# A change to a kernel

A Trainium2 kernel in raw Bass. Each change is traced through the code before it is run; then its result is given, and at the end why.

## The kernel

This version passes the check below. Parts that the changes do not touch are left out, as marked.

~~~python
from contextlib import ExitStack
import concourse.bass as bass
from concourse import mybir
F32 = mybir.dt.float32
F32R = mybir.dt.float32r
I32 = mybir.dt.int32
ALU = mybir.AluOpType
ACT = mybir.ActivationFunctionType
AX = mybir.AxisListType
P = 128
GROUP = 5
WIDE = 2
QUAD = 4
RING0 = 5
PERIOD = 25
NODES_PER = 4
DRAIN0 = 12
BEAT0 = 12
WIN = 32
NODE_TILE = 125
EVEN = 112
EPS = 1e-5
SPILLED = (1, 3, 5, 7, 9)
SPILL_UNITS = ((0, 1), (2, 3), (4, 5), (), ())
PRE_BANKS = (0, 1, 2, 0, 1, 2, 0, 1, 2, 1)
def build(nc, x, xT, src, dst, etype, edge_T, edge_spilled_T, basis, comp, loop_w, bias0,
          W1, b1, W2, b2, Wg, bg, gamma, beta, out):
    N, D = x.shape
    G = src.shape[0]
    TILES = G * GROUP
    DE = edge_T.shape[0]
    NB, NR = basis.shape[0], comp.shape[0]
    C = D // P
    NT = N // NODE_TILE
    PAIRS = G // 2
    QUADS = G // QUAD
    PER = QUAD * GROUP // WIDE
    CHUNKS = -(-TILES // WIDE)
    NWIN = 2 * QUAD * -(-N // (2 * QUAD * WIN))
    STEPS = NWIN // QUAD
    NPAD = NWIN * WIN
# ... lines 42 to 53 left out
    with ctx:
        def sb(name, shape, dt=F32):
            return ctx.enter_context(nc.sbuf_tensor(name, shape, dt))
        def sem(name):
            return ctx.enter_context(nc.semaphore(name))
        bank = [ctx.enter_context(nc.psum_tensor(f"bank{i}", [P, 512], F32)) for i in range(8)]
        ident = sb("ident", [P, P])
# ... lines 61 to 83 left out
        w2 = sb("w2", [P, C, D])
        w2_hi = sb("w2_hi", [P, C, D], F32R)
        w2_lo = sb("w2_lo", [P, C, D], F32R)
        b2_bc = sb("b2_bc", [P, D])
        gamma_bc = sb("gamma_bc", [P, D])
        beta_bc = sb("beta_bc", [P, D])
        sumT1 = sb("sumT1", [P, C, NPAD])
        xT_s = sb("xT_s", [P, C, NODE_TILE])
        stats = sb("stats", [P, 6])
        mv = sb("mv", [P, 2])
        std = sb("std", [P, 1])
        rstd = sb("rstd", [P, 1])
# ... lines 96 to 101 stand in the diff
                return ctx0.enter_context(nc.sbuf_tensor(name, shape, dt))
            sumT0 = sb0("sumT0", [P, KB, NPAD])
            x_rows = sb0("x_rows", [P, RING0 * GROUP, D])
            hot = sb0("hot", [P, GROUP, WIN])
# ... lines 106 to 114 left out
            whot = sb0("whot", [P, 3, GROUP, NB, WIN])
            stage = sb0("stage", [P, KB, NODE_TILE])
            table_s = sb0("table_s", [P, 2 * D])
            x1T = sb0("x1T", [P, C, NODE_TILE])
            e0_f = sb0("e0_f", [DE, 2, WIDE * P])
            e0_r = sb0("e0_r", [P, 2, WIDE * P], F32R)
# ... lines 121 to 143 stand in the diff
        pool_zeroed, floats_ready, iota_ready, rel_ready = (
            sem("pool_zeroed"), sem("floats_ready"), sem("iota_ready"), sem("rel_ready"))
        ext_ready, ext_turned, ext2_ready, span_ready, wide_ready, plan_wide, widest_ready, plan_ready = (
            sem("ext_ready"), sem("ext_turned"), sem("ext2_ready"), sem("span_ready"), sem("wide_ready"),
            sem("plan_wide"), sem("widest_ready"), sem("plan_ready"))
        sums_zero, comp_turned, split_w, w_hi = sem("sums_zero"), sem("comp_turned"), sem("split_w"), sem("w_hi")
        src0_in = [sem(f"src0_in{q}") for q in range(RING0)]
        x_in = [sem(f"x_in{q}") for q in range(RING0)]
        x_last = [sem(f"x_last{q}") for q in range(RING0)]
        x_used = sem("x_used")
        type_hot_ready, comp_prod_ready, comp_e_ready = (
            sem("type_hot_ready"), sem("comp_prod_ready"), sem("comp_e_ready"))
        hot0_ready, whot_ready, sum0_ready, sum0_added, layer0_summed = (
            sem("hot0_ready"), sem("whot_ready"), sem("sum0_ready"), sem("sum0_added"), sem("layer0_summed"))
        late_ready, late_max_ready, late_flag_ready = sem("late_ready"), sem("late_max_ready"), sem("late_flag_ready")
        xT_in = sem("xT_in")
        staged, mixed, stats_ready, var_ready, std_ready, rstd_ready = (
            sem("staged"), sem("mixed"), sem("stats_ready"), sem("var_ready"), sem("std_ready"), sem("rstd_ready"))
        x1_ready, x1_turned, x1T_ready = sem("x1_ready"), sem("x1_turned"), sem("x1T_ready")
        table_mm, table_ready = sem("table_mm"), sem("table_ready")
        sum1_begun, table_out, xb_ready, xb_out = sem("sum1_begun"), sem("table_out"), sem("xb_ready"), sem("xb_out")
        src1_in = [sem(f"src1_in{q}") for q in range(QUAD)]
        edge_in = [sem(f"edge_in{q}") for q in range(2)]
        edge_hi, edge_split = sem("edge_hi"), sem("edge_split")
        row_in = [sem(f"row_in{q}") for q in range(QUAD * GROUP)]
        z_ready, pre_ready, gate_ready, turned = (
            sem("z_ready"), sem("pre_ready"), sem("gate_ready"), sem("turned"))
        hi_ready, lo_ready, core_ready, msg_ready = (
            sem("hi_ready"), sem("lo_ready"), sem("core_ready"), sem("msg_ready"))
# ... lines 173 to 181 stand in the diff
        e0_in, e0_hi, e0_split = [sem(f"e0_in{q}") for q in range(2)], sem("e0_hi"), sem("e0_split")
        z0_ready, z0_kept, z0_out = sem("z0_ready"), sem("z0_kept"), [sem(f"z0_out{q}") for q in range(2)]
        z_in = [sem(f"z_in{j}") for j in range(len(SPILLED))]
        passed = sem("passed")
        out_done = sem("out_done")
        def static(v):
            return isinstance(v, int)
# ... lines 189 to 210 left out
        def node0_at(u, i, lag):
            v = u - lag
            if v < 0:
                v, i = v + PERIOD, i - 1
            if v % RING0 or v == 0:
                return None
            n = NODES_PER * i + v // RING0 - 2
            return None if static(n) and not 0 <= n < NT else n
# ... lines 219 to 241 left out
        def beat_at(k, beat, when):
            if beat is None or k != when % PER:
                return None
            beat = beat - when // PER
            return beat if not static(beat) or 0 <= beat < QUADS - BEAT0 else None
# ... lines 247 to 251 left out
        def chunk_of(tile):
            return tile // WIDE
# ... lines 254 to 260 left out
        def quad_at(k, i, lag):
            if not (at := chunk_at(k, i, lag)):
                return None
            if at[1] == PER - 1:
                return at[2], QUAD
            if static(at[0]) and at[0] == CHUNKS - 1:
                return at[2], G % QUAD
            return None
# ... lines 269 to 275 left out
        def banks_of(u, ten):
            if static(u) and u >= PER * SPILLED_QUADS:
                return ten % 2, 3 - ten % 2
            return PRE_BANKS[ten], None if ten in SPILLED else 3
        def last_use(u, ten, which):
            b = banks_of(u, ten)[which]
            for back in range(1, PER):
                if static(u) and u < back:
                    return None
                if b in banks_of(u - back, (ten - back) % PER):
                    return back, banks_of(u - back, (ten - back) % PER)[0] == b
        def width_of(u):
            return TILES - WIDE * u if static(u) and u == CHUNKS - 1 else WIDE
        def row_slots(u, ten):
            return ten * WIDE, slice(ten * WIDE, ten * WIDE + width_of(u))
# ... lines 291 to 297 stand in the diff
            return bank[banks_of(u, ten)[0]][:, :].rearrange("p (c e) -> p c e", c=C)[:, :, 0:width_of(u) * P]
        def by_edge(first, u, ten):
            return bank[first][:, 0:width_of(u) * D].rearrange("p (j d) -> p j d", d=D)
        def settle(eng):
            eng.sem_inc(passed, 1)
        def nodes(n):
            return bass.ds(n * NODE_TILE, NODE_TILE)
# ... lines 305 to 386 left out
        def _(pool):
# ... lines 388 to 390 left out
            pool.affine_select(out=ident[:, :], in_=ident[:, :], compare_op=ALU.not_equal, fill=1.0,
                               base=0, pattern=[[-1, P]], channel_multiplier=1).then_inc(ident_set, 1)
# ... lines 393 to 418 left out
        def _(act):
# ... lines 420 to 447 left out
            T = NODE_TILE
# ... lines 449 to 505 left out
            def split_hi(four, it):
                g, q = QUAD * it + four, four % 2
                act.wait_ge(edge_in[q], 16 * (2 * it + four // 2 + 1))
                if not (static(g) and g < 2):
                    act.wait_ge(z_ready, PER * it + chunk_of((four - 1) * GROUP - 1) + 1)
                act.activation(edge_r[0:DE, q, :], edge_f[:, q, :], ACT.Copy).then_inc(edge_hi, 1)
            act.activation(unused[:, :], zero[:, :], ACT.Sigmoid)
            split_hi(0, 0)
            split_hi(1, 0)
            def stage_sums(beat):
                if not (static(beat) and beat == 0):
                    act.wait_ge(sum_turned, beat)
                act.activation(f_sum[:, :, :], sumT1[:, :, nodes(beat)], ACT.Copy).then_inc(sum_staged, 1)
            def deviation(beat):
                halves = halves_of(beat)
                if halves.start == 0:
                    act.wait_ge(fvar_ready[0], beat + 1)
                if halves.stop == 2:
# ... lines 524 to 544 stand in the diff
                    if not (static(s) and s == 0):
                        act.wait_ge(sum1_turned, s)
                    act.activation(sum_rows[0:wide, :], bank[6][0:wide, 0:D], ACT.Copy).then_inc(sum1_kept, 1)
                def tick(k, i, beat):
                    if at := chunk_at(k, i, 0):
                        u, ten, _ = at
                        act.wait_ge(turned, u + 1)
                        if not (static(u) and u < 2):
# ... lines 553 to 561 stand in the diff
                        gates = rows[:, row_slots(u, ten)[1], D:2 * D]
                        act.activation(gates, gates, ACT.Sigmoid).then_inc(gate_ready, 1)
                        if static(u) and u == 0:
                            act.wait_ge(core_open, 2)
                        if not (static(u) and u < 2):
                            act.wait_ge(msg_ready, u - 1)
                        act.activation(by_edge(4 + ten % 2, u, ten), b2_bc[:, :].rearrange("p (o d) -> p o d", o=1).to_broadcast(
                            [P, width_of(u), D]), ACT.Copy).then_inc(core_seeded, 1)
# ... lines 570 to 572 left out
                    if windows > 1 and (at := group_at(k, i, 2, GROUP - 1)):
                        g = at[0]
                        settle(act)
                        if static(g) and g == 0:
                            keep(0, P)
                        with act.Fori(1 if static(g) and g == 0 else 0, STEPS) as w:
                            keep(g * STEPS + w, P)
                    if windows == 1:
# ... lines 581 to 607 stand in the diff
                layer1(NWIN)
        @block.tensor
        def _(pe):
            pe.wait_ge(ident_set, 1)
            pe.wait_ge(ext_ready, 2)
            for s in range(2):
                pe.transpose(bank[s][0:G, 0:P], ext[:, s, 0:G], ident[:, :]).then_inc(ext_turned, 1)
            pe.wait_ge(wide_ready, 2)
            for s in range(2):
                pe.matmul(bank[2 + s][:, 0:G], ext_wide[0:G, s, :], ident[0:G, 0:G]).then_inc(plan_wide, 1)
            pe.wait_ge(plan_ready, 2)
            widest = pe.value_load(span_i[0:1, 0:1], min_val=0, max_val=N)
            T = NODE_TILE
# ... lines 621 to 632 left out
            def mix_sums(n, half, in_place=False):
# ... lines 634 to 638 left out
                for k in range(half * KB // 2, (half + 1) * KB // 2):
                    sums = sumT0[:, k, nodes(n)] if in_place else stage[:, k, :]
                    last = pe.matmul(bank[0][0:T, 0:D], sums, basis_sb[:, k, :], start=False,
# ... lines 642 to 648 left out
            def turn_x1(n):
# ... lines 650 to 652 left out
                for c in range(C):
                    last = pe.transpose(bank[1][:, c * T:(c + 1) * T], x1_s[0:T, c * P:(c + 1) * P], ident[0:T, 0:T])
                last.then_inc(x1_turned, 1)
            def table(n):
                pe.wait_ge(x1T_ready, n + 1)
                if not (static(n) and n == 0):
                    pe.wait_ge(table_ready, n)
                for c in range(C):
                    last = pe.matmul(bank[2][0:T, :], x1T[:, c, :], wx[:, c, :], start=(c == 0), stop=(c == C - 1))
                last.then_inc(table_mm, 1)
            def spilled_gates(s, half):
# ... lines 664 to 668 left out
                for j in range(WIDE):
                    lhs = e0_r[:, half, j * P:(j + 1) * P]
                    to = bank[3 + half][:, j * D:(j + 1) * D]
                    pe.matmul(to, lhs, we_hi[:, D:2 * D], start=True, stop=False)
                    last = pe.matmul(to, lhs, we_lo[:, D:2 * D], start=False, stop=True)
                last.then_inc(z0_ready, 1)
            def layer0(windows):
                def step(q, slot, s, first, i):
# ... lines 677 to 679 left out
                    for j in range(GROUP):
                        if j == GROUP - 1 and i is not None:
                            pe.wait_ge(x_last[q], 16 * (i + 1))
                        for c in range(C):
                            last = pe.matmul(bank[5 + slot][:, c * NB * WIN:(c + 1) * NB * WIN],
# ... lines 685 to 688 left out
                def group(q, g, i):
# ... lines 690 to 694 left out
                    first = static(g) and g == 0
# ... lines 696 to 732 left out
                if windows == 1:
# ... lines 734 to 738 left out
                        whole(n)
            with pe.If(widest < WIN):
                layer0(1)
# ... lines 742 to 754 stand in the diff
                    pe.wait_ge(hot1_ready, hots)
                    if not (static(s) and s == 0):
                        pe.wait_ge(sum1_kept, s)
                    for j in range(GROUP):
                        for four in range(groups):
                            last = pe.matmul(bank[6][four * WIN:(four + 1) * WIN, 0:D], hot1[:, four, j, :],
                                             msg[:, first_msg(four) + j, :], start=(j == 0), stop=(j == GROUP - 1))
                    last.then_inc(sum1_ready, 1)
                def turn(s, wide):
                    pe.wait_ge(sum1_kept, s + 1)
                    if not (static(s) and s == 0):
                        pe.wait_ge(sum1_added, QUAD * s)
                    settle(pe)
                    for c in range(C):
# ... lines 769 to 774 stand in the diff
                    if at := group_at(k, i, lag, 0):
                        pe.wait_ge(edge_split, at[0] + 1)
                    mine = banks_of(u, ten)
                    for which in range(1 if spilled(u, ten) else 2):
                        if last := last_use(u, ten, which):
                            pe.wait_ge(lo_ready if last[1] else pre_ready, u - last[0] + 1)
# ... lines 781 to 783 left out
                    for c in range(C):
                        for part in (we_hi, we_lo):
                            last = pe.matmul(bank[mine[0]][:, c * 2 * P:(c * 2 + width) * P],
                                             part[:, c * P:(c + 1) * P], edges,
                                             start=(c == 0 and part is we_hi), stop=False, skip_group_check=True)
                    for j in range(0 if spilled(u, ten) else width):
                        lhs = pair[:, (at + j) * P:(at + j + 1) * P]
                        to = bank[mine[1]][:, j * D:(j + 1) * D]
                        pe.matmul(to, lhs, we_hi[:, D:2 * D], start=True, stop=False)
                        last = pe.matmul(to, lhs, we_lo[:, D:2 * D], start=False, stop=True)
                    last.then_inc(z_ready, 1)
                def turn_rows(u, ten, it):
                    at, _ = row_slots(u, ten)
                    width = width_of(u)
                    for j in range(width):
                        pe.wait_ge(row_in[at + j], row_count(ten, it))
                        for c in range(C):
                            to = (c * 2 + j) * P
                            last = pe.matmul(bank[banks_of(u, ten)[0]][:, to:to + P], rows[:, at + j, c * P:(c + 1) * P],
                                             ident[:, :], is_transpose=True, start=False,
                                             stop=(j == width - 1 and c == C - 1), skip_group_check=True)
                    last.then_inc(turned, 1)
                def second_product(u, ten):
                    pe.wait_ge(lo_ready, u + 1)
                    pe.wait_ge(core_seeded, u + 1)
                    for j in range(width_of(u)):
                        to = bank[4 + ten % 2][:, j * D:(j + 1) * D]
                        for c in range(C):
                            hi = h_hi[:, ten % 2, c, j * P:(j + 1) * P]
                            lo = h_lo[:, ten % 2, c, j * P:(j + 1) * P]
                            pe.matmul(to, hi, w2_hi[:, c, :], start=False, stop=False, skip_group_check=True)
                            pe.matmul(to, hi, w2_lo[:, c, :], start=False, stop=False, skip_group_check=True)
                            last = pe.matmul(to, lo, w2_hi[:, c, :], start=False, stop=(c == C - 1),
                                             skip_group_check=True)
                    last.then_inc(core_ready, 1)
                def tick(k, i, beat):
                    if at := chunk_at(k, i, 0):
                        turn_rows(*at)
                    if chunk_at(k, i, -1):
# ... lines 823 to 852 stand in the diff
                    pe.matmul(bank[4 + b][:, :], we_hi[:, 0:P], we_hi[:, :]).then_inc(core_open, 1)
# ... lines 854 to 860 stand in the diff
                        turn_sums(n)
            with pe.If(widest < WIN):
                layer1(1)
# ... lines 864 to 866 left out
        def _(dve):
# ... lines 868 to 881 left out
            dve.tensor_reduce(ext2[0:G, 0:1], bank[0][0:G, 0:P], AX.X, ALU.min).then_inc(ext2_ready, 1)
# ... lines 883 to 897 left out
            for i in range(G // PERIOD):
                first = i * NODES_PER * NODE_TILE
# ... lines 900 to 919 left out
            def base_of(g):
                at = base_row[0:1, g:g + 1] if static(g) else base_row[0:1, bass.ds(g, 1)]
                return dve.value_load(at, min_val=0, max_val=NPAD - WIN)
            def make_hot(to, g, window, ready):
                shape = [P, GROUP, WIN]
                ends, first = (dst_rel, 0) if window is None else (dst_f, window * WIN)
                return dve.tensor_tensor(
                    to,
                    ends[:, bass.ds(g * GROUP, GROUP)].rearrange("p (j o) -> p j o", o=1).to_broadcast(shape),
                    iota[:, bass.ds(first, WIN)].rearrange("p (o w) -> p o w", o=1).to_broadcast(shape),
                    ALU.is_equal).then_inc(ready, 1)
            def layer0(windows):
                def comp_of_edges(g):
# ... lines 933 to 945 left out
                    dve.tensor_reduce(comp_e[:, :, :], comp_prod[:, :, :, :], AX.X, ALU.add).then_inc(comp_e_ready, 1)
                    dve.wait_ge(comp_e_ready, g + 1)
                def weigh(slot, g, s, window, first):
# ... lines 949 to 953 left out
                    dve.tensor_tensor(
# ... lines 955 to 957 left out
                        ALU.mult).then_inc(whot_ready, 1)
                def add(slot, s, base):
                    dve.wait_ge(sum0_ready, s + 1)
                    if not (static(s) and s == 0):
                        dve.wait_ge(sum0_added, s)
                    to = sumT0[:, :, bass.ds(base, WIN)]
                    dve.tensor_tensor(to, to, bank[5 + slot][:, 0:KB * WIN].rearrange("p (k w) -> p k w", k=KB),
                                      ALU.add).then_inc(sum0_added, 1)
                def release_rows():
# ... lines 967 to 972 stand in the diff
                            weigh(slot0(q), g, g, None, static(g) and g < 2)
                        if u == 1 and static(i) and i == 0:
                            split_weights()
                        if not static(i) or 0 < PERIOD * i + u <= G:
                            g = PERIOD * i + u
# ... lines 978 to 984 stand in the diff
                            dve.wait_ge(sum0_added, G)
                            dve.sem_inc(layer0_summed, 1)
                    periods(dve, time)
                else:
                    def group(q, g, i):
                        comp_of_edges(g)
                        settle(dve)
                        first = static(g) and g == 0
                        if first:
# ... lines 994 to 1038 left out
            T = NODE_TILE
            def variance0(n):
# ... lines 1041 to 1045 left out
            def norm0(n):
                dve.wait_ge(std_ready, n + 1)
                dve.reciprocal(rstd[0:T, :], std[0:T, :]).then_inc(rstd_ready, 1)
                if not (static(n) and n == 0):
                    dve.wait_ge(x1_turned, n)
                dve.wait_ge(rstd_ready, n + 1)
                dve.tensor_scalar(x1_s[0:T, :], bank[0][0:T, 0:D], mv[0:T, 0:1], rstd[0:T, 0:1], ALU.subtract,
                                  ALU.mult).then_inc(x1_ready, 1)
            def add_beta(n):
# ... lines 1055 to 1057 left out
                dve.tensor_tensor(xb_s[0:T, :], x1_s[0:T, :], beta_bc[0:T, :], ALU.add).then_inc(xb_ready, 1)
            def table(n):
                dve.wait_ge(table_mm, n + 1)
                if not (static(n) and n == 0):
                    dve.wait_ge(table_out, 32 * n)
                dve.tensor_tensor(table_s[0:T, :], bank[2][0:T, :], bx_bc[0:T, :], ALU.add).then_inc(table_ready, 1)
# ... lines 1064 to 1067 left out
            dve.wait_ge(sums_zero, KB + C)
            def split_lo(g, q):
                dve.wait_ge(edge_hi, g + 1)
                dve.tensor_tensor(edge_r[DE:P, q, :], edge_f[:, q, :], edge_r[0:DE, q, :].bitcast(F32),
                                  ALU.subtract).then_inc(edge_split, 1)
            def variance(h, n, of):
                dve.bn_stats(f_stats[0:T, h, :], of).then_inc(fstats_ready[h], 1)
                dve.wait_ge(fstats_ready[h], n + 1)
                settle(dve)
                dve.bn_aggr(f_mv[0:T, h, :], f_stats[0:T, h, :]).then_inc(fvar_ready[h], 1)
# ... lines 1078 to 1099 stand in the diff
            def bases_of(s, groups):
                _, values = nc.values_load_multi_w_load_instructions(
                    base_row[0:1, bass.ds(QUAD * s, groups)], engines=(mybir.EngineType.DVE,),
                    min_val=0, max_val=NPAD - WIN)
                return values
            bases = []
            def layer1(windows):
                split_lo(0, 0)
                split_lo(1, 1)
                dve.wait_ge(sum1_begun, NT)
                def spread(four, g, s, window):
# ... lines 1111 to 1116 stand in the diff
                    if not (static(before) and before == 0):
                        dve.wait_ge(sum1_added, before)
                    to = sumT1[:, :, bass.ds(base, WIN)]
                    turned_rows = bank[7][:, 0:C * P].rearrange("p (c w) -> p c w", c=C)
                    dve.tensor_tensor(to, to, turned_rows[:, :, four * WIN:(four + 1) * WIN],
# ... lines 1122 to 1128 stand in the diff
                        dve.tensor_tensor(msg[:, msg_slots(u, ten), :], rows[:, row_slots(u, ten)[1], D:2 * D],
                                          by_edge(4 + ten % 2, u, ten), ALU.mult).then_inc(msg_ready, 1)
                    if at := chunk_at(k, i, 0):
                        u, ten, it = at
                        at, slots = row_slots(u, ten)
                        for j in range(width_of(u)):
                            dve.wait_ge(row_in[at + j], row_count(ten, it))
                        gates = rows[:, slots, D:2 * D]
                        if spilled(u, ten):
                            j = SPILLED.index(ten)
                            dve.wait_ge(z_in[j], 16 * (it + 1))
# ... lines 1140 to 1143 left out
                        dve.tensor_tensor(gates, z, gates, ALU.add).then_inc(pre_ready, 1)
                    if at := chunk_at(k, i, 2):
                        weigh_messages(*at)
                    if at := chunk_at(k, i, 0):
                        u, ten, it = at
                        dve.wait_ge(hi_ready, u + 1)
                        half, wide = ten % 2, width_of(u) * P
                        dve.scalar_tensor_tensor(out=h_lo[:, half, :, 0:wide], in0=pre_turned(u, ten), scalar=0.0,
                                                 in1=h_hi[:, half, :, 0:wide].bitcast(F32), op0=ALU.max,
                                                 op1=ALU.subtract).then_inc(lo_ready, 1)
                    if at := group_at(k, i, -3, 0):
                        split_lo(at[0], at[1] % 2)
# ... lines 1156 to 1172 stand in the diff
                        def step(w):
                            s = g * STEPS + w
                            for four in range(QUAD):
                                spread(four, g, s, QUAD * w + four)
                            for four in range(QUAD):
                                add(s, four, (QUAD * w + four) * WIN, QUAD * s + four)
                        first = static(g) and g == 0
                        if first:
                            step(0)
                        with dve.Fori(1 if first else 0, STEPS) as w:
                            step(w)
                    if windows == 1:
                        if (m := beat_at(k, beat, 2 * PER + 1)) is not None:
# ... lines 1186 to 1216 stand in the diff
                layer1(NWIN)
def kernel(x, src, dst, edge_attr_64, edge_type_8, L0_gnn_basis, L0_gnn_comp, L0_gnn_loop_weight,
           L0_gnn_bias_param, L1_gnn_W1, L1_gnn_b1, L1_gnn_W2, L1_gnn_b2, L1_gnn_Wg, L1_gnn_bg,
# ... lines 1220 to 1224 left out
    N, D = x.shape
# ... lines 1226 to 1253 left out
~~~

## The check

Each version is built for the chip and then run in the instruction-level simulator with its race detector on. The run must end, and the outputs must be finite and agree with the reference within bounds. A version can fail by a data race, a semaphore race, a deadlock, NaN or inf, wrong values, a read of memory that it has not written, or a refusal by the build. The simulator fills memory that was never written with NaN and refuses most reads of bytes that still belong to an earlier tile.

## Change 1, to the kernel above

~~~diff
--- before.py
+++ after.py
@@ -96,6 +96,7 @@
         late = sb("late", [1, G])
         late_f = sb("late_f", [1, 2])
         eps = sb("eps", [P, 1])
+        unused = sb("unused", [P, 1])
         ctx0 = ExitStack()
         with ctx0:
             def sb0(name, shape, dt=F32):
@@ -121,23 +122,22 @@
             z0_s = sb0("z0_s", [P, 2, WIDE * D])
         edge_f = sb("edge_f", [DE, 2, GE])
         edge_r = sb("edge_r", [P, 2, GE], F32R)
+        z_s = sb("z_s", [P, len(SPILLED), WIDE * D])
         h_hi = sb("h_hi", [P, 2, C, 2 * P], F32R)
         h_lo = sb("h_lo", [P, 2, C, 2 * P], F32R)
-        msg = sb("msg", [P, QUAD * GROUP, D])
-        hot1 = sb("hot1", [P, QUAD, GROUP, WIN])
+        msg = sb("msg", [P, (QUAD + 1) * GROUP, D])
+        hot1 = sb("hot1", [P, QUAD + 1, GROUP, WIN])
         sum_rows = sb("sum_rows", [P, D])
         f_xb = sb("f_xb", [P, NT, D])
         f_sum = sb("f_sum", [P, C, NODE_TILE])
         f_z = sb("f_z", [P, D])
         f_out = sb("f_out", [P, D])
         rows = sb("rows", [P, QUAD * GROUP, 2 * D])
-        z_s = sb("z_s", [P, len(SPILLED), WIDE * D])
         f_stats = sb("f_stats", [P, 2, 6])
         f_mv = sb("f_mv", [P, 2, 2])
         f_std = sb("f_std", [P, 2, 1])
         f_rstd = sb("f_rstd", [P, 2, 1])
         f_shift = sb("f_shift", [P, 2, 1])
-        unused = sb("unused", [P, 1])
         ident_set, iota_set, consts = sem("ident_set"), sem("iota_set"), sem("consts")
         edges_in, weights_in = sem("edges_in"), sem("weights_in")
         core_open, core_seeded = sem("core_open"), sem("core_seeded")
@@ -173,9 +173,10 @@
         hot1_ready, sum1_ready, sum1_kept, sum1_turned, sum1_added, layer1_summed = (
             sem("hot1_ready"), sem("sum1_ready"), sem("sum1_kept"), sem("sum1_turned"), sem("sum1_added"),
             sem("layer1_summed"))
+        last_turned = sem("last_turned")
         xb_in = sem("xb_in")
-        sum_staged, sum_turned, z_normed, gammas_in, r_ready = (
-            sem(s) for s in ("sum_staged", "sum_turned", "z_normed", "gammas_in", "r_ready"))
+        sum_staged, sum_turned, centred, r_ready = (
+            sem(s) for s in ("sum_staged", "sum_turned", "centred", "r_ready"))
         fstats_ready, fvar_ready = ([sem(f"{s}{h}") for h in range(2)] for s in ("fstats_ready", "fvar_ready"))
         fstd_ready, frstd_ready, fshift_ready, out_normed = (
             sem(s) for s in ("fstd_ready", "frstd_ready", "fshift_ready", "out_normed"))
@@ -291,7 +292,10 @@
         def edge_slots(ten):
             return ten * WIDE % (2 * GROUP)
         def msg_slots(u, ten):
-            return slice(ten * WIDE, ten * WIDE + width_of(u))
+            first = QUAD * GROUP if static(u) and u >= PER * QUADS else 0
+            return slice(first + ten * WIDE, first + ten * WIDE + width_of(u))
+        def msgs_of(g, own):
+            return GROUP * (QUAD if static(g) and g == G - 1 else own)
         def row_count(ten, it):
             return 16 * (it + 1)
         def pre_turned(u, ten):
@@ -524,21 +528,16 @@
                     act.wait_ge(fvar_ready[1], beat)
                 act.activation(f_std[0:T, halves, :], f_mv[0:T, halves, 1:2], ACT.Sqrt,
                                bias=eps[0:T, 0:1]).then_inc(fstd_ready, 1)
-            def norms(beat):
-                act.wait_ge(fshift_ready, beat + 1)
-                if not (static(beat) and beat == 0):
-                    if not (static(beat) and beat == 1):
-                        act.wait_ge(out_done, 16 * (beat - 1))
-                    act.activation(f_out[0:T, :], f_z[0:T, :], ACT.Identity, scale=f_rstd[0:T, 1, :],
-                                   bias=f_shift[0:T, 1, :]).then_inc(out_normed, 1)
-                if not (static(beat) and beat == NT):
-                    if not (static(beat) and beat == 0):
-                        act.wait_ge(out_normed, beat)
-                    act.activation(f_z[0:T, :], bank[7][0:T, D:2 * D], ACT.Identity, scale=f_rstd[0:T, 0, :],
-                                   bias=f_shift[0:T, 0, :]).then_inc(z_normed, 1)
-                if not (static(beat) and beat == 0):
-                    act.wait_ge(out_normed, beat)
-                    act.dma_start(out[nodes(beat - 1), :], f_out[0:T, :]).then_inc(out_done, 16)
+            def finish(beat):
+                if static(beat) and beat == 0:
+                    return
+                act.wait_ge(fshift_ready, beat)
+                if not (static(beat) and beat == 1):
+                    act.wait_ge(out_done, 16 * (beat - 1))
+                act.activation(f_out[0:T, :], f_z[0:T, :], ACT.Identity, scale=f_rstd[0:T, 1, :],
+                               bias=f_shift[0:T, 1, :]).then_inc(out_normed, 1)
+                act.wait_ge(out_normed, beat)
+                act.dma_start(out[nodes(beat - 1), :], f_out[0:T, :]).then_inc(out_done, 16)
             def layer1(windows):
                 def keep(s, wide):
                     act.wait_ge(sum1_ready, s + 1)
@@ -553,9 +552,8 @@
                             act.wait_ge(core_ready, u - 1)
                         act.activation(h_hi[:, ten % 2, :, 0:width_of(u) * P], pre_turned(u, ten),
                                        ACT.Relu).then_inc(hi_ready, 1)
-                    if windows == 1 and (at := quad_at(k, i, 3)):
-                        s, groups = at
-                        keep(s, groups * WIN)
+                    if windows == 1 and not (static(i) and i == QUADS) and (at := quad_at(k, i, 3)):
+                        keep(at[0], P)
                     if at := chunk_at(k, i, 0):
                         u, ten, _ = at
                         act.wait_ge(pre_ready, u + 1)
@@ -581,27 +579,29 @@
                         if (m := beat_at(k, beat, 9)) is not None:
                             act.wait_ge(sum1_added, QUAD * i)
                             stage_sums(m)
-                        if (m := beat_at(k, beat, PER + 1)) is not None:
+                        in_loop = not (static(i) and i == QUADS)
+                        if in_loop and (m := beat_at(k, beat, PER + 1)) is not None:
                             deviation(m)
-                        if (m := beat_at(k, beat, PER + 4)) is not None:
-                            act.wait_ge(sum1_turned, i)
-                            norms(m)
+                        if in_loop and (m := beat_at(k, beat, PER + 4)) is not None:
+                            finish(m)
                 ticks(act, tick)
-                act.wait_ge(layer1_summed, 1)
                 if windows == 1:
-                    stage_sums(NT - 1)
+                    deviation(NT - 2)
+                    keep(QUADS - 1, P)
+                    finish(NT - 2)
                     deviation(NT - 1)
-                    norms(NT - 1)
+                    finish(NT - 1)
                 else:
+                    act.wait_ge(layer1_summed, 1)
                     stage_sums(0)
                     deviation(0)
-                    norms(0)
+                    finish(0)
                     with act.Fori(1, NT) as n:
                         stage_sums(n)
                         deviation(n)
-                        norms(n)
+                        finish(n)
                 deviation(NT)
-                norms(NT)
+                finish(NT)
             with act.If(widest < WIN):
                 layer1(1)
             with act.Else():
@@ -742,13 +742,17 @@
             with pe.Else():
                 layer0(NWIN)
             pe.wait_ge(split_w, 4)
-            def turn_sums(beat):
-                pe.wait_ge(sum_staged, beat + 1)
+            def turn_sums(beat, in_place=False):
+                if in_place:
+                    pe.wait_ge(sum1_added, G)
+                else:
+                    pe.wait_ge(sum_staged, beat + 1)
                 if not (static(beat) and beat == 0):
-                    pe.wait_ge(z_normed, beat)
+                    pe.wait_ge(centred, beat)
                 settle(pe)
                 for c in range(C):
-                    last = pe.transpose(bank[7][0:T, D + c * P:D + (c + 1) * P], f_sum[:, c, :], ident[:, :])
+                    sums = sumT1[:, c, nodes(beat)] if in_place else f_sum[:, c, :]
+                    last = pe.transpose(bank[7][0:T, D + c * P:D + (c + 1) * P], sums, ident[:, :])
                 last.then_inc(sum_turned, 1)
             def layer1(windows):
                 def sums(s, groups, first_msg, hots):
@@ -769,6 +773,15 @@
                         last = pe.transpose(bank[7][:, c * P:c * P + wide], sum_rows[0:wide, c * P:(c + 1) * P],
                                             ident[0:wide, 0:wide])
                     last.then_inc(sum1_turned, 1)
+                def sums_turned():
+                    pe.wait_ge(msg_ready, CHUNKS)
+                    pe.wait_ge(hot1_ready, G)
+                    for c in range(C):
+                        for j in range(GROUP):
+                            last = pe.matmul(bank[3][:, c * WIN:(c + 1) * WIN],
+                                             msg[:, QUAD * GROUP + j, c * P:(c + 1) * P], hot1[:, QUAD, j, :],
+                                             start=(j == 0 and c == 0), stop=(j == GROUP - 1), skip_group_check=True)
+                    last.then_inc(last_turned, 1)
                 def edge_products(k, i, lag):
                     u, ten, _ = chunk_at(k, i, lag)
                     width = width_of(u)
@@ -823,30 +836,33 @@
                         edge_products(k, i, -1)
                     if at := chunk_at(k, i, 1):
                         second_product(at[0], at[1])
-                    if windows == 1 and (at := quad_at(k, i, 2)):
+                    if windows == 1 and (at := quad_at(k, i, 4 if static(i) and i == QUADS else 2)):
                         s, groups = at
-                        pe.wait_ge(msg_ready, PER * s + chunk_of(groups * GROUP - 1) + 1)
-                        sums(s, groups, lambda four: GROUP * four, QUAD * s + groups)
+                        if groups == QUAD:
+                            pe.wait_ge(msg_ready, PER * (s + 1))
+                            sums(s, groups, lambda four: GROUP * four, QUAD * (s + 1))
+                    if windows == 1 and static(i) and i == QUADS and k == 3:
+                        sums_turned()
                     if windows > 1 and (at := group_at(k, i, 2, GROUP - 1)):
                         g, own, it = at
                         pe.wait_ge(msg_ready, PER * it + chunk_of(own * GROUP + GROUP - 1) + 1)
                         settle(pe)
                         def step(w):
                             s = g * STEPS + w
-                            sums(s, QUAD, lambda four: GROUP * own, QUAD * (s + 1))
+                            sums(s, QUAD, lambda four: msgs_of(g, own), QUAD * (s + 1))
                             turn(s, P)
                         first = static(g) and g == 0
                         if first:
                             step(0)
                         with pe.Fori(1 if first else 0, STEPS) as w:
                             step(w)
-                    if windows == 1 and (at := quad_at(k, i, 4)):
+                    if windows == 1 and (at := quad_at(k, i, 4)) and at[1] == QUAD:
                         if (m := beat_at(k, beat, PER + k)) is not None:
-                            if static(i) and i == QUADS and k > 4:
-                                pe.wait_ge(z_normed, m + 1)
+                            if static(i) and i == QUADS:
+                                pe.wait_ge(centred, m + 1)
                             else:
                                 pe.wait_ge(fstats_ready[0], m + 1)
-                        turn(at[0], at[1] * WIN)
+                        turn(at[0], P)
                     if windows == 1 and (m := beat_at(k, beat, PER)) is not None:
                         turn_sums(m)
                 for b in range(2):
@@ -854,7 +870,7 @@
                 edge_products(0, 0, 0)
                 ticks(pe, tick)
                 if windows == 1:
-                    turn_sums(NT - 1)
+                    turn_sums(NT - 1, True)
                 else:
                     turn_sums(0)
                     with pe.Fori(1, NT) as n:
@@ -967,6 +983,10 @@
                     dve.sem_inc(x_used, 1)
                 if windows == 1:
                     def time(u, i):
+                        if (n := node0_at(u, i, 4)) is not None:
+                            norm0(n)
+                        if (n := node0_at(u, i, 5)) is not None:
+                            table(n)
                         if at := group0_at(u, i):
                             g, q = at
                             comp_of_edges(g)
@@ -978,7 +998,7 @@
                             add(slot0(u - 1), g - 1, base_of(g - 1))
                             release_rows()
                         spill(u % RING0, PERIOD // RING0 * i + u // RING0)
-                        for lag, work in ((3, variance0), (4, norm0), (5, add_beta), (6, table)):
+                        for lag, work in ((3, variance0), (4, add_beta)):
                             if (n := node0_at(u, i, lag)) is not None:
                                 work(n)
                         if u == 0 and static(i) and i == G // PERIOD:
@@ -1078,22 +1098,26 @@
             def variance_of_sums(beat):
                 dve.wait_ge(sum_turned, beat + 1)
                 variance(0, beat, bank[7][0:T, D:2 * D])
-            def scale_and_shift(beat):
+            def scale(beat):
                 halves = halves_of(beat)
                 dve.wait_ge(fstd_ready, beat + 1)
                 dve.reciprocal(f_rstd[0:T, halves, :], f_std[0:T, halves, :]).then_inc(frstd_ready, 1)
                 dve.wait_ge(frstd_ready, beat + 1)
-                dve.scalar_tensor_tensor(out=f_shift[0:T, halves, :], in0=f_mv[0:T, halves, 0:1], scalar=-1.0,
-                                         in1=f_rstd[0:T, halves, :], op0=ALU.mult,
-                                         op1=ALU.mult).then_inc(fshift_ready, 1)
-            def scale_by_gamma(beat):
-                dve.wait_ge(z_normed, beat + 1)
-                dve.tensor_tensor(f_z[0:T, :], f_z[0:T, :], gamma_bc[0:T, :], ALU.mult).then_inc(gammas_in, 1)
+                if not (static(beat) and beat == 0):
+                    dve.scalar_tensor_tensor(out=f_shift[0:T, 1, :], in0=f_mv[0:T, 1, 0:1], scalar=-1.0,
+                                             in1=f_rstd[0:T, 1, :], op0=ALU.mult,
+                                             op1=ALU.mult).then_inc(fshift_ready, 1)
+            def centre(beat):
+                if not (static(beat) and beat == 0):
+                    dve.wait_ge(out_normed, beat)
+                dve.scalar_tensor_tensor(out=f_z[0:T, :], in0=bank[7][0:T, D:2 * D], scalar=f_mv[0:T, 0, 0:1],
+                                         in1=gamma_bc[0:T, :], op0=ALU.subtract, op1=ALU.mult).then_inc(centred, 1)
             def add_residual(beat):
-                dve.wait_ge(gammas_in, beat + 1)
-                dve.tensor_tensor(f_z[0:T, :], f_z[0:T, :],
-                                  f_xb[0:T, bass.ds(beat, 1), :].rearrange("p o d -> p (o d)"),
-                                  ALU.add).then_inc(r_ready, 1)
+                dve.wait_ge(centred, beat + 1)
+                settle(dve)
+                dve.scalar_tensor_tensor(out=f_z[0:T, :], in0=f_z[0:T, :], scalar=f_rstd[0:T, 0, :],
+                                         in1=f_xb[0:T, bass.ds(beat, 1), :].rearrange("p o d -> p (o d)"),
+                                         op0=ALU.mult, op1=ALU.add).then_inc(r_ready, 1)
             def variance_of_residual(beat):
                 dve.wait_ge(r_ready, beat + 1)
                 variance(1, beat, f_z[0:T, :])
@@ -1111,6 +1135,12 @@
                     if four == 0 and not (static(s) and s == 0):
                         dve.wait_ge(sum1_ready, s)
                     make_hot(hot1[:, four, :, :], g, window, hot1_ready)
+                def add_last(base):
+                    dve.wait_ge(last_turned, 1)
+                    dve.wait_ge(sum1_added, G - 1)
+                    to = sumT1[:, :, bass.ds(base, WIN)]
+                    dve.tensor_tensor(to, to, bank[3][:, 0:C * WIN].rearrange("p (c w) -> p c w", c=C),
+                                      ALU.add).then_inc(sum1_added, 1)
                 def add(s, four, base, before):
                     if four == 0:
                         dve.wait_ge(sum1_turned, s + 1)
@@ -1122,7 +1152,7 @@
                                       ALU.add).then_inc(sum1_added, 1)
                 def tick(k, i, beat):
                     def weigh_messages(u, ten, it):
-                        if ten == 0 and not (static(it) and it == 0):
+                        if ten == 0 and not (static(it) and it in (0, QUADS)):
                             dve.wait_ge(sum1_ready, it if windows == 1 else QUAD * STEPS * it)
                         dve.wait_ge(gate_ready, u + 1)
                         dve.wait_ge(core_ready, u + 1)
@@ -1156,17 +1186,19 @@
                     if windows == 1:
                         if at := group_at(k, i, 3, 0):
                             g, four, it = at
-                            spread(four, g, it, None)
-                        early, late_two = (5, 6) if static(i) and i == QUADS else (7, 9)
-                        if at := quad_at(k, i, early):
-                            bases[:] = bases_of(*at)
-                            if (m := beat_at(k, beat, PER + k)) is not None:
-                                dve.wait_ge(z_normed, m + 1)
-                            for four in range(min(at[1], 2)):
-                                add(at[0], four, bases[four], QUAD * at[0] + four)
-                        if at := quad_at(k, i, late_two):
-                            for four in range(2, at[1]):
-                                add(at[0], four, bases[four], QUAD * at[0] + four)
+                            if static(g) and g == G - 1:
+                                make_hot(hot1[:, QUAD, :, :], g, None, hot1_ready)
+                            else:
+                                spread(four, g, it, None)
+                        if at := quad_at(k, i, 7):
+                            if at[1] == QUAD and not (static(i) and i == QUADS):
+                                bases[:] = bases_of(*at)
+                                for four in range(2):
+                                    add(at[0], four, bases[four], QUAD * at[0] + four)
+                        if at := quad_at(k, i, 9):
+                            if at[1] == QUAD and not (static(i) and i == QUADS):
+                                for four in range(2, QUAD):
+                                    add(at[0], four, bases[four], QUAD * at[0] + four)
                     elif at := group_at(k, i, 2, GROUP - 1):
                         g = at[0]
                         settle(dve)
@@ -1186,31 +1218,39 @@
                             variance_of_residual(m)
                         if (m := beat_at(k, beat, PER + 1)) is not None:
                             variance_of_sums(m)
-                        if (m := beat_at(k, beat, PER + 3)) is not None:
-                            scale_and_shift(m)
-                        if (m := beat_at(k, beat, PER + 5)) is not None:
-                            scale_by_gamma(m)
+                        in_loop = not (static(i) and i == QUADS)
+                        if in_loop and (m := beat_at(k, beat, PER + 3)) is not None:
+                            scale(m)
+                        if in_loop and (m := beat_at(k, beat, PER + 5)) is not None:
+                            dve.wait_ge(sum1_turned, i)
+                            centre(m)
                         if (m := beat_at(k, beat, 2 * PER)) is not None:
                             add_residual(m)
                 ticks(dve, tick)
-                dve.wait_ge(sum1_added, G * windows)
-                dve.sem_inc(layer1_summed, 1)
                 def whole(beat):
                     variance_of_sums(beat)
-                    scale_and_shift(beat)
-                    scale_by_gamma(beat)
+                    scale(beat)
+                    centre(beat)
                     add_residual(beat)
                     variance_of_residual(beat)
                 dve.wait_ge(xb_in, 16 * NT)
                 if windows == 1:
+                    scale(NT - 2)
+                    centre(NT - 2)
                     add_residual(NT - 2)
                     variance_of_residual(NT - 2)
+                    bases[:] = bases_of(QUADS - 1, QUAD)
+                    for four in range(QUAD):
+                        add(QUADS - 1, four, bases[four], QUAD * (QUADS - 1) + four)
+                    add_last(base_of(G - 1))
                     whole(NT - 1)
                 else:
+                    dve.wait_ge(sum1_added, G * windows)
+                    dve.sem_inc(layer1_summed, 1)
                     whole(0)
                     with dve.Fori(1, NT) as n:
                         whole(n)
-                scale_and_shift(NT)
+                scale(NT)
             with dve.If(widest < WIN):
                 layer1(1)
             with dve.Else():
~~~

### Trace

1. The hunks in order.
- `unused` moves ahead of `ctx0`. `z_s` moves up behind `edge_r`. `msg` goes from 20 to 25 slots, and `hot1` from 4 to 5.
- Semaphores: `last_turned` and `centred` are added, `z_normed` and `gammas_in` removed.
- `msg_slots` sends chunks from `PER * QUADS` on to slots 20 and up. `msgs_of` is added.
- ACT: `norms` becomes `finish`. `keep` and `finish` move to the tail for trip QUADS. `layer1_summed` is awaited only in the wide path.
- PE: `turn_sums` gains `in_place`, `sums_turned` (bank 3) is added, and the last quad's `sums` and `turn` get new ticks.
- DVE layer 0: `norm0` and `table` go to the front of `time`, `table` at lag 5 instead of 6.
- DVE layer 1: `scale`, `centre` (bank 7), a fused `add_residual`, `add_last`, and a new tail.

2. Sizes. The printed constants fit G = 125, N = 2500, D = 256: `G // PERIOD` = 5 trips of 4 nodes give NT = 20, QUADS = 31, QUADS − BEAT0 = 19 = NT − 1 beats, CHUNKS = 313. The last trip has chunks 310, 311 and 312, of widths 2, 2 and 1, all in group 124. These values are inferred, since the shapes are left out. They match the new `if groups == QUAD` split.

3. Placement. With `GE` taken as 640, `edge_f` and `edge_r` take 10240 bytes and `z_s` ends at 20480. `h_hi` and `h_lo` end at 28672, `msg` at 54272, `hot1` at 57472, `sum_rows` at 58496, `f_xb` at 78976, `f_sum` at 79976, `f_z` and `f_out` at 82048, `rows` at 123008. The growth is 5760 bytes, under buffers that reuse the `ctx0` space.
Does the load of `z_s` now land on `sumT0` while `mix_sums(..., in_place)` still reads it? `z_s` now covers bytes 10240 to 20480, which is `sumT0` row k = 1. The waits ahead of that load are in left-out lines, so this is not decided. The later `rows` overlay is gathered from the node table, whose stores read `table_s`; its gate is left out too.

4. Layer 0 order. `norm0(n)` at lag 4 precedes `add_beta(n)` at lag 4 in the same `time`, and `variance0(n)` ran a unit earlier. The data order therefore holds. `table(n)` waits `table_mm` n + 1 before this unit's `weigh`. Could PE sit in the same unit's group, waiting for `whot_ready`, before its own `table(n)`? The PE schedule is left out. This stays an open deadlock risk.

5. Message slots. `weigh_messages` skips the `sum1_ready` wait when `it` is QUADS. Chunk 310 has ten = 0 and writes `msg` 20:22, 311 writes 22:24, 312 writes 24:25. Quad 30 holds 0:20, so nothing is overwritten. Group 124's one-hot goes to `hot1` slot 4, used once. In the wide path `msgs_of(124, 0)` gives 20, the same slots.

6. PE in trip 31. At k = 3, `second_product` does chunk 312. Then `quad_at(3, 31, 4)` names chunk 309, so `sums(30, ...)` waits `msg_ready` 310, `hot1_ready` 124 and `sum1_kept` 30. `sums_turned` waits `msg_ready` 313 and `hot1_ready` 125. DVE makes the one-hot at k = 3 (lag 3 of chunk 310) and the last messages at k = 4. Those need `core_ready` 313, already issued by PE, and `gate_ready` 313. No cycle.

7. Bank 3. The last gate product may sit there: chunk 312 has ten = 2, so `3 - ten % 2` = 3. `msg_ready` 313 follows `gate_ready` 313, which follows `pre_ready` 313, DVE's read of that bank. So the new matmuls start after it.
The flags: `start=(j == 0 and c == 0)` clears the bits of the whole bank in the four written quadrants. Columns 32 to 63 are then clear, so c = 1, j = 0 overwrites and j = 1..4 add, as the Trainium skill's PSUM page describes for groups on disjoint columns. Shapes: `msg` [128, 128] stationary and `hot1` [128, 32] moving give [128, 32] per c. `add_last` reads 64 columns as (c w), which matches.

8. Bank 7 in a middle trip, i = 20, m = 7. `turn_sums(7)` waits `sum_staged` 8, and ACT stages only after `sum1_added` 80, so trip 19's DVE adds are finished. It also waits `centred` 7. `turn(19)` waits `fstats_ready[0]` 8. `centre(7)` waits `sum1_turned` 20. The adds at k = 6 and k = 8 are on the same DVE queue as `centre`.
Did the removed `z_normed` wait before `add` guard anything still present? It kept DVE apart from ACT's read of bank 7. `finish` reads only `f_z`, so that reader is gone.

9. `f_z` and scalars. `add_residual(6)` at k = 0 and its variance precede `deviation(7)`. `scale(7)` raises `fshift_ready` to 7, since beat 0 adds none. `finish(7)` waits 7 and raises `out_normed` to 7, and `centre(7)` waits 7 before overwriting `f_z`. `finish` waits `out_done` 16·6 before rewriting `f_out`.
Is the scalar pointer stale, which the Trainium skill's VectorE page warns of for an unwaited same-engine result? `f_mv[..., 0, ...]` is covered through `fvar_ready`, ACT and `fstd_ready`. `f_rstd` is covered by `frstd_ready`, and `f_z` by `centred`. The next writes of both follow `out_normed`, `r_ready` or `sum_turned`.

10. Arithmetic. `(z − mean)·gamma` times rstd, plus `f_xb`, equals the old `(z·rstd − mean·rstd)·gamma + f_xb`. `centre` has one PSUM tensor input and one SBUF tensor input. `add_residual`'s two SBUF inputs both start at partition 0. Both are legal.

11. Tail by hand. PE after `sums_turned` waits `centred` 19 and then, inside `turn(30)`, `sum1_kept` 31. ACT: `deviation(18)` needs `fvar_ready` 19 and 18. Variance 18 of the sums and 17 of the residual run at k = 1 of trip 31. `keep(30)` needs `sum1_ready` 31, already issued. `finish(18)` needs `fshift_ready` 18. DVE: `scale(18)` gives it, and `centre(18)` waits `out_normed` 18 and gives `centred` 19. PE then turns, `add(30, ...)` brings `sum1_added` to 124, and `add_last` to 125.
`turn_sums(19, True)` waits 125 and `centred` 19, reads `sumT1` columns 2375 to 2499, and raises `sum_turned` to 20. `deviation(19)` needs `fvar_ready` 20 and 19. `finish(19)` and `centre(19)` meet at 19. `scale(20)` brings `fshift_ready` to 20 for `finish(20)`. All close.

12. Counts left over. `sum1_added` ends at 125 and `hot1_ready` at 4·31 + 1 = 125. No add of quad 30 runs in trip 31, so none is doubled. Quad 29 is added at k = 6 and k = 8 of trip 30. `layer1_summed` keeps its increment in the wide path, where ACT waits for it.

13. Weighing. No printed line gives a failure. The riskiest printed access is `sums_turned` into bank 3, closed by `pe.wait_ge(msg_ready, CHUNKS)`. Two matters remain unseen: the gates on loading `z_s` over `sumT0` and on the `rows` overlay (a race), and PE's place for `table` against the earlier DVE wait (a deadlock). The forecast is a pass, with those as the residual risk.

Verdict before the run: it passes the check (chance of passing: 77 in 100).

### Result

The version passed the check. It also gave the right result on a Trainium2 chip.

## Why change 1 passed

A near version failed with a data race:

~~~text
RaceCondition: Single-core race (core 0)
WRITE(unused) without proper synchronization with prior op READ(table_s) that updates table_out to 624, but this WRITE only waited on table_out >= 608. The prior op is SDMA packets on HWDGE queue of Activation (qActDynamicHW) engines 0,1,2,3,4,5,6,7,8,9,10,11,12,13,14,15 (#94 on engine 0).
Prior Instruction I-1371 : ACT DMACopy wait:S[table_ready]>=20 out=[dt.float32@node_table_set+1216000:[[512, 112], [1, 512]]] in=[dt.float32@table_s_set:[[512, 112], [1, 512]]] queue=qActDynamicHW mode=Copy oob_is_err=True cce_op=AluOpType.bypass single_packet=False ant_dge_precooked=True  update:S[table_out]+=16
[cut]
~~~

From that version to this one:

~~~diff
--- before.py
+++ after.py
@@ -97,4 +97,5 @@
         late_f = sb("late_f", [1, 2])
         eps = sb("eps", [P, 1])
+        unused = sb("unused", [P, 1])
         ctx0 = ExitStack()
         with ctx0:
@@ -122,4 +123,5 @@
         edge_f = sb("edge_f", [DE, 2, GE])
         edge_r = sb("edge_r", [P, 2, GE], F32R)
+        z_s = sb("z_s", [P, len(SPILLED), WIDE * D])
         h_hi = sb("h_hi", [P, 2, C, 2 * P], F32R)
         h_lo = sb("h_lo", [P, 2, C, 2 * P], F32R)
@@ -132,5 +134,4 @@
         f_out = sb("f_out", [P, D])
         rows = sb("rows", [P, QUAD * GROUP, 2 * D])
-        z_s = sb("z_s", [P, len(SPILLED), WIDE * D])
         f_stats = sb("f_stats", [P, 2, 6])
         f_mv = sb("f_mv", [P, 2, 2])
@@ -138,5 +139,4 @@
         f_rstd = sb("f_rstd", [P, 2, 1])
         f_shift = sb("f_shift", [P, 2, 1])
-        unused = sb("unused", [P, 1])
         ident_set, iota_set, consts = sem("ident_set"), sem("iota_set"), sem("consts")
         edges_in, weights_in = sem("edges_in"), sem("weights_in")
~~~

It holds because `unused = sb("unused", [P, 1])` now stands before `ctx0 = ExitStack()`, so it shares no bytes with the `sb0` buffers. In the near version it stood after `f_shift`, in space that reuses the closed `ctx0` buffers, and the message puts it on `table_s`.

Its writer is likely `act.activation(unused[:, :], zero[:, :], ACT.Sigmoid)`; the writing instruction is cut from the message. The reader is named: I-1371, ACT's queued store of `table_s` rows after `table_ready` 20. Its completion brings `table_out` to 624 (39 × 16), while the write had waited only for 608 (38 × 16). ACT had issued the store, but nothing showed that the store had finished reading. The deciding rule comes from the message and from the Trainium skill's page on DMA: only the full completion count shows that a DMA is done, and issue order does not.

No wait is added between the two versions; the change moves the scratch away. The `z_s` move alone leaves the bytes ahead of the old `unused` slot the same in total, so it does not cure this pair. The gates on loading `z_s` and `rows` over old `ctx0` space are left out; the simulator run reported no race there. The chip run gave the right result.

The trace in hindsight. The forecast was right, but the main risk was missed: step 1 lists the move of `unused`, and no later step tests it. Step 3 looked at reuse of `ctx0` space only for `z_s` and `rows`, and named `table_s` only as the source of the node table.

Step 8 is false in "`finish` reads only `f_z`": it also reads `f_rstd` and `f_shift`. Its point that bank 7 lost its ACT reader there stands. Its count of 80 is false too: `stage_sums(7)` runs at k = 9 of trip 19, so `act.wait_ge(sum1_added, QUAD * i)` waits for 76. That is the count after trip 19's adds of quad 18, so the conclusion that those adds are finished holds. Step 1 is also false in saying that the last quad's `turn` gets a new tick: only `sums` moves, and `turn` stays at `quad_at(k, i, 4)`.

Step 2's inferred sizes agree with the message: `table_ready` 20, and 1216000 / 512 = 2375 = 19 × 125. Steps 3 and 4 left doubts on left-out lines, `z_s` over `sumT0`, the `rows` overlay, and `table` against PE. The pass settles them for the simulated run.

To carry over. When buffers grow or move over space that a closed allocation scope releases, check every tile placed there, throwaway scratch included, for a wait on the full completion count of each DMA that still reads the old bytes.
